# A change to a kernel

A Trainium2 kernel in raw Bass. Each change is traced through the code before it is run; then its result is given, and at the end why.

## The inputs

The reference program's inputs, by name, type and shape:

~~~text
x: float32 [2, 2048, 512]
ctx_1024: float32 [2, 77, 512]
mask_BxS2_ff1: float32 [2, 77]
g_xattn: float32 [2]
g_ffn: float32 [2]
L0_xattn_Wq: float32 [512, 512]
L0_xattn_bq: float32 [512]
L0_xattn_Wk: float32 [512, 512]
L0_xattn_bk: float32 [512]
L0_xattn_Wv: float32 [512, 512]
L0_xattn_bv: float32 [512]
L0_xattn_Wo: float32 [512, 512]
L0_xattn_bo: float32 [512]
L0_ffn_rhs: float32 [512, 512]
L1_xattn_Wq: float32 [1024, 512]
L1_xattn_Wk: float32 [1024, 512]
L1_xattn_Wv: float32 [1024, 512]
L1_xattn_Wo: float32 [512, 1024]
L1_xattn_bo: float32 [512]
L1_ffn_prototypes: float32 [32, 512]
L1_ffn_B: float32 [32, 16, 512]
L1_ffn_A: float32 [32, 512, 16]
L1_ffn_bias: float32 [32, 512]
L1_ffn_temp: float32 []
~~~

## The kernel

This version passes the check below. Parts that the changes do not touch are left out, as marked.

~~~python
from contextlib import ExitStack
import concourse.bass as bass
from concourse import mybir
P = 128
D = 512
FT = D // P
B, T = 2, 2048
TILES = B * T // P
PER_B = T // P
HEADS = 16
KEYS = 77
HK = HEADS * KEYS
# ... lines 13 to 15 left out
PROTOS, RANK = 32, 16
# ... lines 17 to 24 left out
QSC = 2.0 ** -19
OSC = 2.0 ** -14
HS = 2.0 ** 6
WTS = 2.0 ** 5
SLOTS = 6
# ... lines 30 to 32 left out
AX = mybir.AxisListType.X
# ... lines 34 to 38 left out
def build(nc, x, ctx_in, mask, g_xattn, g_ffn, Wq0, bq0, Wk0, bk0, Wv0, bv0, Wo0, bo0, rhs,
          Wq1, Wk1, Wv1, Wo1, bo1, protos, Bw, Aw, biasw, temp, out):
    with ExitStack() as ctx:
        def sb(name, shape, dt=F32):
            return ctx.enter_context(nc.sbuf_tensor(name, shape, dt))
        def sem(name):
            return ctx.enter_context(nc.semaphore(name))
        PS = ctx.enter_context(nc.psum_tensor("PS", [P, 8, 512], F32))
# ... lines 47 to 89 left out
        rests = [None, arena(HK), None]
# ... lines 91 to 101 left out
        rests[2] = arena(D)
# ... lines 103 to 111 left out
        WT = f32kf[:, 2048:2048 + 2 * D].rearrange("p (u f n) -> p u f n", u=2, f=FT)
# ... lines 113 to 129 left out
        rests[0] = f32kf[:, FT * D + kw + vw:FT * D + kw + vw + HK]
# ... lines 131 to 143 left out
        praw = f32kf[:, 7424:7424 + D]
        ident = sb("ident", [P, P])
        sel16 = sb("sel16", [P, P], BF16)
        ones32 = sb("ones32", [P, P])
        e80 = sb("e80", [P, P])
        iota32 = sb("iota32", [P, PROTOS])
        gates = sb("gates", [P, 4])
        tinv = sb("tinv", [P, 1])
        magic = sb("magic", [P, 2])
        half = sb("half", [P, 2])
        mone = sb("mone", [P, 1])
        bias_q = sb("bias_q", [P, 3, 4])
        mk = sb("mk", [P, B, KEYS])
        amx = sb("amx", [P, 6, 8])
        amr = sb("amr", [P, 6, 8])
        amxe = sb("amxe", [P, 4])
        amre = sb("amre", [P, 4])
        sc = sb("sc", [P, 16])
        st = sb("st", [P, 2, 2, 6])
        mv = sb("mv", [P, 2, 2, 2])
        rstd = sb("rstd", [P, 2, 2, 3])
        mx = sb("mx", [P, 2, HEADS])
        smx = sb("smx", [P, 2, 3, HEADS])
        lsb = sb("lsb", [P, 2, 4])
        rt = sb("rt", [P, 2, PROTOS])
        m8 = sb("m8", [P, 8])
        i8 = sb("i8", [P, 8], U32)
        rw = sb("rw", [P, 16])
        x2 = sb("x2", [P, 2])
        oh = sb("oh", [P, 2, PROTOS])
        wt = sb("wt", [P, PROTOS])
        tg = sb("tg", [P, 8])
        def scores_bank(k):
            return PS[:, S_BANK + k, 0:BANK_HEADS[k] * KEYS]
        def by_head(ap):
            return ap.rearrange("p (h k) -> p h k", k=KEYS)
        def scores_parts():
            two = PS[:, S_BANK:S_BANK + 2, 0:6 * KEYS].rearrange("p b (h k) -> p b h k", k=KEYS)
            return [(two, slice(0, 12 * KEYS), slice(0, 12), (2, 6)),
                    (by_head(PS[:, S_BANK + 2, 0:4 * KEYS]), slice(12 * KEYS, HK), slice(12, 16), (4,))]
        def cut(ap, shape):
            return ap.rearrange("p (a b) -> p a b", a=shape[0]) if len(shape) == 2 else ap
        KBlk = [KB.rearrange("p (j b k) -> p j b k", j=tiles_of(l), b=B) for l in range(2)]
        VBlk = VB.rearrange("p (j c) -> p j c", j=8)
        VTl = VT.rearrange("p (j b k) -> p j b k", j=8, b=B)
        s_const = sem("consts_made")
        s_constv = sem("scalar_inputs_used")
        s_x = [sem(f"x_loaded_in_{name}_steps") for name in ("even", "odd")]
        s_hi = sem("weights0_hi")
        s_v_turned = sem("values0_turned")
        s_v_hi = sem("values0_hi")
        s_v_lo = sem("values0_lo")
        s_small = sem("small_inputs_loaded")
        s_ctx = sem("context_loaded")
        s_slot = [sem(f"chunk_slot{i}_loaded") for i in range(SLOTS)]
        s_wq = sem("wq_loaded")
        s_early = sem("experts_loaded")
        s_praw = sem("prototypes_loaded")
        s_bo = sem("bo_loaded")
        s_zero = sem("setup_zeroed")
        s_pad = sem("probs_padded")
        s_cT_ps = sem("context_turned")
        s_cT = sem("context_turned_copied")
        s_turn = sem("chunk_turned")
        s_turned = sem("chunk_turned_copied")
        s_kv_ps = sem("kv_projected")
        s_kv = sem("kv_copied")
        s_am = sem("absmax_per_partition")
        s_amr = sem("absmax_over_partitions")
        s_ame = sem("expert_absmax_per_partition")
        s_amre = sem("expert_absmax_over_partitions")
        s_sc = sem("scales_step")
        s_scale = sem("scales_ready")
        s_escale = sem("expert_scales_ready")
        s_kf_ps = sem("folded_keys_product")
        s_kfh = sem("folded_keys_hi")
        s_kfl = sem("folded_keys_lo")
        s_vb = sem("value_window_filled")
        s_vw_ps = sem("folded_values_product")
        s_vwh = sem("folded_values_hi")
# ... lines 224 to 229 stand in the diff
        s_rq = sem("rhs_step")
        s_pr_ps = sem("prototypes_turned")
        s_pr = sem("prototypes_step")
        s_p2_ps = sem("prototype_norms")
        s_dw = sem("expert_weights_hi")
        s_dwl = sem("expert_weights_lo")
        s_gate = sem("gates_ready")
        L = {}
        for name in ("stats", "mean_var", "var_eps", "rstd", "ln", "ln_hi", "ln_lo", "x_T", "scores", "max",
                     "shifted", "exp", "sum", "inv_sum", "probs", "probs_hi", "probs_lo", "p_T_hi", "p_T_lo", "attn_out",
                     "x_attn", "f_stats", "f_mean_var", "f_var_eps", "f_rstd", "f_ln", "absmax", "lhs_scale",
                     "lhs_inv", "quant", "quant_int", "q_T", "ffn0_out", "ffn0_scaled", "x_ffn0",
                     "q", "q_hi", "q_lo", "pv", "pv_hi", "pv_lo", "scaled_inv", "ln_bias", "f_ln_bias", "quant_scaled", "quant_round", "ffn0_col",
                     "sq_sum", "d_hi", "d_lo", "d_T", "hidden", "dots", "dist_a", "dist_b", "best", "best_at",
                     "route", "gap", "gap_exp", "weighted", "h_hi", "w_hi", "h_lo", "w_lo", "h_T", "ffn1_out",
                     "x_ffn1", "stored"):
            L[name] = sem(name)
        def chunk_list(layer):
            n = tiles_of(layer)
            by_rows = ((Wk0, Wv0, Wq0), (Wk1, Wv1))[layer]
            wo = (Wo0, Wo1)[layer]
            src = [w[P * j:P * j + P, :] for w in by_rows for j in range(n)]
            src += [wo[:, P * j:P * j + P].rearrange("(q p) c -> p q c", p=P) for j in range(n)]
            return src
        chunks0 = 4 * tiles_of(0)
        n_exp = 2 * FT
        first_kv = 2 * tiles_of(0)
        first_link = 9
        units = B * FT
        x_first = 4
        VALUE_BANKS = 5
        LN_AT = B * ROWT - 5
        def values_bank(v):
            return 8 - VALUE_BANKS + v % VALUE_BANKS
        x_rows = x.rearrange("b (t p) d -> p (b t) d", p=P)
        def setup0():
            J, hpt = tiles_of(0), per_tile(0)
            dhd = P // hpt
            chunks = chunk_list(0)
            n_kv = 2 * J
            with nc.Block() as block:
                @block.sync
                def _(sp):
                    sp.dma_start(craw[0:KEYS], ctx_in.rearrange("b k d -> k b d")).then_inc(s_ctx, 16)
                    for c, src in enumerate(chunks):
                        if c >= SLOTS:
                            sp.wait_ge(s_turn, c - SLOTS + 1)
                        dst = ring[:, c % SLOTS, :]
                        if c >= n_kv + J:
                            dst = dst.rearrange("p (q c) -> p q c", q=FT)
                        sp.dma_start(dst, src).then_inc(s_slot[c % SLOTS], 16)
                        if c in (n_kv + J - 1, len(chunks) - 1):
                            k = c // (len(chunks) - 1)
                            tiles = slice(x_first * k, x_first * k + x_first)
                            sp.dma_start(X[:, tiles, :], x_rows[:, tiles, :]).then_inc(s_x[k], 16)
                    sp.dma_start(rraw, rhs.rearrange("(f p) o -> p f o", p=P)).then_inc(s_rhs, 16)
                    sp.wait_ge(L["ln_lo"], 1)
                    sp.dma_start_transpose(xT.rearrange("p w f t -> p (w f) t"),
                                           xs.rearrange("p w d -> p (w d)")).then_inc(L["x_T"], 16)
                @block.gpsimd
                def _(pool):
                    pool.memset(ident[:], 0.0).then_inc(s_const, 1)
                    pool.memset(e80[:], 0.0).then_inc(s_const, 1)
                    pool.memset(sel16[:], 0.0).then_inc(s_const, 1)
                    pool.wait_ge(s_const, 3)
                    pool.affine_select(out=ident[:], in_=ident[:], compare_op=ALU.not_equal, fill=1.0, base=0,
                                       pattern=[[-1, P]], channel_multiplier=1)
                    pool.affine_select(out=e80[:], in_=e80[:], compare_op=ALU.not_equal, fill=1.0,
                                       base=-(HK % P), pattern=[[1, P]], channel_multiplier=P).then_inc(s_const, 1)
                    pool.memset(amx[:], 0.0)
                    pool.memset(amxe[:], 0.0)
                    pool.memset(KB, 0.0).then_inc(s_zero, 1)
                    pool.memset(V0, 0.0).then_inc(s_zero, 1)
                    pool.memset(ones32[:], 1.0)
                    pool.memset(magic[:, 0:1], MAGIC)
                    pool.memset(magic[:, 1:2], -MAGIC)
                    pool.memset(half[:, 0:1], -0.5)
                    pool.memset(half[:, 1:2], 0.5)
                    pool.memset(mone[:], -1.0)
                    pool.iota(iota32[:], [[1, PROTOS]], base=0, channel_multiplier=0,
                              allow_small_or_imprecise_dtypes=True).then_inc(s_zero, 1)
                    pool.wait_ge(s_zero, 3)
                    pool.wait_ge(L["mean_var"], 1)
                    pool.tensor_scalar(rstd[:, 0, 0, 0:1], mv[:, 0, 0, 1:2], EPS, None, ALU.add).then_inc(L["var_eps"], 1)
                    pool.wait_ge(L["var_eps"], 1)
                    pool.tensor_tensor(rstd[:, 0, 0, 1:2], rstd[:, 0, 0, 0:1], half[:, 0:1],
                                       ALU.pow).then_inc(L["rstd"], 1)
                    pool.wait_ge(L["rstd"], 1)
                    pool.tensor_scalar(rstd[:, 0, 0, 2:3], mv[:, 0, 0, 0:1], rstd[:, 0, 0, 1:2], -1.0, ALU.mult,
                                       ALU.mult).then_inc(L["ln_bias"], 1)
                    pool.wait_ge(L["ln_bias"], 1)
                    pool.wait_ge(s_am, 1)
                    pool.partition_all_reduce(amr[:].rearrange("p a b -> p (a b)"), amx[:].rearrange("p a b -> p (a b)"),
                                              P, RMAX).then_inc(s_amr, 1)
                    pool.wait_ge(s_amr, 1)
                    for n in range(2):
                        for item in range(3):
                            row_rest(pool, item, n)
                @block.scalar
                def _(act):
                    act.dma_start(tg[:, 0:2], g_xattn.partition_broadcast(P)).then_inc(s_small, 16)
                    act.dma_start(tg[:, 2:4], g_ffn.partition_broadcast(P)).then_inc(s_small, 16)
                    act.dma_start(tg[:, 4:5], temp.partition_broadcast(P)).then_inc(s_small, 16)
                    act.dma_start(mk[32:33], mask.rearrange("(a b) k -> a b k", a=1)).then_inc(s_small, 16)
                    for k, vec in enumerate((bq0, bk0, bv0)):
                        act.dma_start(bias_q[:, k, :], vec.rearrange("(j p) -> p j", p=P),
                                      allow_slow_non_contiguous=True).then_inc(s_small, 16)
                    act.dma_start(BO, bo0.partition_broadcast(P)).then_inc(s_bo, 16)
                    act.wait_ge(s_small, 16 * 7)
                    act.activation(gates[:], tg[:, 0:4], ACT.Tanh).then_inc(s_gate, 1)
                    act.wait_ge(s_cT_ps, 1)
                    act.copy(cT, PS[:, 0:2, 0:2 * B * KEYS].rearrange("p a (f k) -> p a f k", f=2)).then_inc(s_cT, 1)
                    for c in range(len(chunks)):
                        act.wait_ge(s_turn, c + 1)
                        src = PS[:, G6 + c % 2, :]
                        if 2 <= c < n_kv:
                            act.wait_ge(s_kv_ps, c - 1)
                        if c < n_kv:
                            dst = WT[:, c % 2].rearrange("p f n -> p (f n)")
                        else:
                            dst = WQT0[:, c - n_kv] if c < n_kv + J else WOT0[:, c - n_kv - J]
                        act.copy(dst, src).then_inc(s_turned, 1)
                    act.wait_ge(L["ln_bias"], 1)
                    act.activation(xn, X[:, 0, :], ACT.Identity, bias=rstd[:, 0, 0, 2:3],
                                   scale=rstd[:, 0, 0, 1:2]).then_inc(L["ln"], 1)
                    act.wait_ge(L["ln"], 1)
                    act.activation(xs[:, 0], xn, ACT.Copy, scale=XS).then_inc(L["ln_hi"], 1)
                    act.wait_ge(s_scale, 1)
                    for n, (halves16, raw, k) in enumerate(weights0):
                        act.activation(halves16[:, 0], raw, ACT.Copy, scale=sc[:, k:k + 1]).then_inc(s_hi, 1)
                        if n == 1:
                            for item in range(3):
                                row_piece(act, item, 0)
                    for n, group in enumerate(groups_v):
                        act.wait_ge(s_v_turned, n + 1)
# ... lines 365 to 372 stand in the diff
                def _(pe):
                    def turn(c):
                        pe.wait_ge(s_slot[c % SLOTS], 16 * (c // SLOTS + 1))
                        if c >= 2:
                            pe.wait_ge(s_turned, c - 1)
                        for q in range(FT):
                            mm = pe.transpose(PS[:, G6 + c % 2, P * q:P * q + P], ring[:, c % SLOTS, P * q:P * q + P],
                                              ident[:])
                        mm.then_inc(s_turn, 1)
                    def project(c):
                        pe.wait_ge(s_turned, c + 1)
                        if c >= 2:
                            pe.wait_ge(s_kv, c - 1)
                        for f in range(FT):
                            mm = pe.matmul(PS[:, 4 + c % 2, 0:B * KEYS], WT[:, c % 2, f, :], cT[:, f, :],
                                           start=(f == 0), stop=(f == FT - 1))
                        mm.then_inc(s_kv_ps, 1)
                    pe.wait_ge(s_const, 4)
                    pe.wait_ge(s_ctx, 16)
                    for b in range(B):
                        for f in range(FT):
                            mm = pe.transpose(PS[:, f // 2, B * KEYS * (f % 2) + KEYS * b:B * KEYS * (f % 2) + KEYS * b + KEYS],
                                              craw[0:KEYS, b, P * f:P * f + P], ident[0:KEYS, 0:KEYS])
                    mm.then_inc(s_cT_ps, 1)
                    turn(0)
                    pe.wait_ge(s_cT, 1)
                    for c in range(len(chunks)):
                        if c + 1 < len(chunks):
                            turn(c + 1)
                        if c < n_kv:
                            project(c)
                    pe.wait_ge(s_kv, n_kv)
                    for b in range(B):
                        for p in range(HEADS // 2):
                            j, r = divmod(2 * p, hpt)
                            mm = pe.matmul(PS[:, 3 * b + p // 3, 2 * KEYS * (p % 3):2 * KEYS * (p % 3) + 2 * KEYS],
                                           bias_q[:, 0, j:j + 1].to_broadcast([P, P]),
                                           KBlk[0][:, j, b, KEYS * r:KEYS * r + 2 * KEYS], start=True, stop=True)
                        mm.then_inc(s_row_ps, 1)
                    pe.wait_ge(s_turned, len(chunks))
                    for n, group in enumerate(groups_v):
                        if n >= 2:
                            pe.wait_ge(s_v_lo, n - 1)
                        for m, (b, j, i) in enumerate(group):
                            c = 512 * (FT * b + j) + P * (i - first_row_tile(0, j))
                            mm = pe.transpose(PS[:, G6 + n % 2, P * m:P * m + P], V0[:, c:c + P], ident[:])
                        mm.then_inc(s_v_turned, 1)
                @block.vector
                def _(dve):
                    done = [0]
                    def link(ins):
                        done[0] += 1
                        ins.then_inc(s_sc, 1)
                        dve.wait_ge(s_sc, done[0])
                    def largest(kind, j, src):
                        return dve.tensor_reduce(amx[:, kind, j:j + 1], src, AX, ALU.max, apply_absolute_value=True)
                    def lo_half(n):
                        halves16, raw, k = weights0[n]
                        dve.wait_ge(s_hi, n + 1)
                        dve.scalar_tensor_tensor(halves16[:, 1], raw, sc[:, k:k + 1], halves16[:, 0], ALU.mult,
                                                 ALU.subtract)
                    dve.wait_ge(s_const, 4)
                    for q in range(0, P, 32):
                        dve.memset(sel16[q:q + 1, :], 1.0)
                    dve.wait_ge(s_zero, 2)
                    dve.wait_ge(s_small, 16 * 7)
                    dve.tensor_reduce(amx[:, 5, 0:2], bias_q[:, 1:3, :], AX, ALU.max, apply_absolute_value=True)
                    for c in range(n_kv):
                        dve.wait_ge(s_kv_ps, c + 1)
                        j = c % J
                        src = PS[:, 4 + c % 2, 0:B * KEYS]
                        largest(1 + c // J, j, src)
                        src = src.rearrange("p (b k) -> p b k", b=B)
                        off = 0 if c < J else hpt * KEYS * j - P * first_row_tile(0, j)
                        block_of = KBlk[0] if c < J else V0.rearrange("p (b j c) -> p j b c", b=B, j=J)
                        for r in range(hpt):
                            rows = slice(dhd * r, dhd * r + dhd)
                            ins = dve.tensor_scalar(block_of[rows, j, :, off + KEYS * r:off + KEYS * r + KEYS], src[rows],
                                                    bias_q[rows, 1 + c // J, j:j + 1], None, ALU.add)
                        ins.then_inc(s_kv, 1)
                    dve.wait_ge(s_x[0], 16)
                    dve.bn_stats(st[:, 0, 0, :], X[:, 0, :]).then_inc(L["stats"], 1)
                    dve.wait_ge(L["stats"], 1)
                    dve.bn_aggr(mv[:, 0, 0, :], st[:, 0, 0, :]).then_inc(L["mean_var"], 1)
                    for c in range(2 * J):
                        dve.wait_ge(s_turned, n_kv + c + 1)
                        ins = largest(0, c, WQT0[:, c]) if c < J else largest(3, c - J, WOT0[:, c - J])
                    ins.then_inc(s_am, 1)
                    dve.wait_ge(s_amr, 1)
                    link(dve.tensor_reduce(sc[:, 4:8], amr[:, 0:4], AX, ALU.max))
                    link(dve.tensor_tensor(sc[:, 5:7], sc[:, 5:7], amr[:, 5, 0:2], ALU.add))
                    link(dve.tensor_scalar(sc[:, 4:8], sc[:, 4:8], TINY, None, ALU.max))
                    link(dve.reciprocal(sc[:, 8:12], sc[:, 4:8]))
                    link(dve.tensor_scalar(sc[:, 8:12], sc[:, 8:12], WS, None, ALU.mult))
                    dve.scalar_tensor_tensor(sc[:, 2:3], sc[:, 4:5], float(dhd) ** -0.5 / (XS * QSC * WS * WS), sc[:, 5:6],
                                             ALU.mult, ALU.mult)
                    dve.scalar_tensor_tensor(sc[:, 12:13], sc[:, 8:9], XS * QSC, sc[:, 9:10], ALU.mult, ALU.mult)
                    dve.wait_ge(s_gate, 1)
                    link(dve.scalar_tensor_tensor(sc[:, 3:4], sc[:, 6:7], 1.0 / (PSC * OSC * WS * WS), sc[:, 7:8],
                                                  ALU.mult, ALU.mult))
                    dve.tensor_scalar(sc[:, 3:4], sc[:, 3:4], gates[:, 0:1], None, ALU.mult)
                    dve.scalar_tensor_tensor(sc[:, 13:14], sc[:, 10:11], PSC * OSC, sc[:, 11:12], ALU.mult,
# ... lines 475 to 490 stand in the diff
                    dve.reciprocal(tinv[:], tg[:, 5:6])
        def row_terms(item, rows):
            if item == 2:
                return [(BO[rows], slice(0, D), False)]
            return [(PS[rows, 3 * item:3 * item + 2, 0:6 * KEYS], slice(0, 12 * KEYS), True),
                    (PS[rows, 3 * item + 2, 0:4 * KEYS], slice(12 * KEYS, HK), False)]
        def row_of(item):
            return row[:, item, :] if item < 2 else rowbo
        def halves(ap, two):
            return ap.rearrange("p (a k) -> p a k", a=2) if two else ap
        def row_piece(act, item, n):
# ... lines 502 to 525 stand in the diff
            dst = row_of(item)
            dve.wait_ge(s_row[item], 1)
            if item == 2:
                dve.memset(dst[32:33], 0.0)
            else:
                dve.tensor_scalar(by_head(dst[32:33]), mk[32:33, item:item + 1, :].to_broadcast([1, HEADS, KEYS]),
                                  1.0, NEG, ALU.not_equal, ALU.mult)
        def rhs_absmax(dve):
            dve.wait_ge(s_rhs, 16)
            dve.tensor_reduce(rabs, rraw.rearrange("p f o -> p o f"), AX, ALU.max,
                              apply_absolute_value=True).then_inc(s_rmax, 1)
        def rhs_scales(dve):
            dve.wait_ge(s_rmaxr, 1)
            dve.tensor_scalar(cg, cg, TINY, 1.0 / INT8_MAX, ALU.max, ALU.mult).then_inc(s_rq, 1)
            dve.wait_ge(s_rq, 1)
            dve.reciprocal(rabs, cg).then_inc(s_rq, 1)
            dve.wait_ge(s_rq, 2)
            dve.tensor_scalar(cg, cg, gates[:, 2:3], None, ALU.mult)
            dve.tensor_tensor(rraw, rraw, rabs.unsqueeze(1).to_broadcast([P, FT, D]), ALU.mult).then_inc(s_rq, 1)
        def quantise_rhs(dve):
            dve.wait_ge(s_rq, 3)
            dve.tensor_scalar(rraw, rraw, MAGIC, MAGIC + INT8_MAX, ALU.add, ALU.min).then_inc(s_rq, 1)
            dve.wait_ge(s_rq, 4)
            dve.tensor_scalar(rq, rraw, MAGIC - INT8_MAX, -MAGIC, ALU.max, ALU.add).then_inc(s_rq, 1)
        def setup1():
            J, hpt = tiles_of(1), per_tile(1)
            dhd = P // hpt
            chunks = chunk_list(1)
            n_kv = 2 * J
            l0 = chunks0
            e0 = chunks0
            a0 = e0 + n_exp
            turned_all = a0 + len(chunks)
            kv0 = first_kv
            n0 = TILES
            scaling = float(dhd) ** -0.5
            with nc.Block() as block:
                @block.sync
                def _(sp):
                    sp.dma_start(craw[0:KEYS], ctx_in.rearrange("b k d -> k b d")).then_inc(s_ctx, 16)
                    for c, src in enumerate(chunks):
                        if c >= SLOTS:
                            sp.wait_ge(s_turn, a0 + c - SLOTS + 1)
                        dst = ring[:, (l0 + c) % SLOTS, :]
                        if c >= n_kv:
                            dst = dst.rearrange("p (q c) -> p q c", q=FT)
                        sp.dma_start(dst, src).then_inc(s_slot[(l0 + c) % SLOTS], 16)
                    sp.wait_ge(L["ln_lo"], n0 + 1)
                    sp.dma_start_transpose(xT.rearrange("p w f t -> p (w f) t"),
                                           xs.rearrange("p w d -> p (w d)")).then_inc(L["x_T"], 16)
                @block.gpsimd
                def _(pool):
                    pool.memset(BO, 0.0)
                    pool.memset(KB, 0.0).then_inc(s_zero, 1)
                    pool.memset(VB, 0.0).then_inc(s_zero, 1)
                    pool.wait_ge(s_zero, 5)
                    def fill_window(b, j):
                        off = hpt * KEYS * j - P * first_row_tile(1, j)
                        for r in range(hpt):
                            rows = slice(dhd * r, dhd * r + dhd)
                            last = pool.tensor_copy(VBlk[rows, j, off + KEYS * r:off + KEYS * r + KEYS],
                                                    VTl[rows, j, b, :])
                        last.then_inc(s_vb, 1)
                    for j in range(J):
                        if j == 0:
                            pool.wait_ge(s_ame, 1)
                            pool.partition_all_reduce(amre[:], amxe[:], P, RMAX).then_inc(s_amre, 1)
                            pool.wait_ge(s_amre, 1)
                        pool.wait_ge(s_kv, kv0 + J + j + 1)
                        fill_window(0, j)
                    pool.wait_ge(s_vb, J)
                    for n, kinds in enumerate((slice(0, 2), slice(2, 5))):
                        pool.wait_ge(s_am, n + 2)
                        pool.partition_all_reduce(amr[:, kinds].rearrange("p a b -> p (a b)"),
                                                  amx[:, kinds].rearrange("p a b -> p (a b)"),
                                                  P, RMAX).then_inc(s_amr, 1)
                        pool.wait_ge(s_amr, n + 2)
                    for j in range(J):
                        pool.wait_ge(s_vw_ps, last_row_tile(1, j) + 1)
                        fill_window(1, j)
# ... lines 606 to 615 left out
                def _(act):
                    act.dma_start(praw[0:PROTOS, :], protos).then_inc(s_praw, 16)
                    for c in range(n_exp):
                        act.wait_ge(s_turn, e0 + c + 1)
                        dst = (btf if c < FT else adf)[:, :, P * (c % FT):P * (c % FT) + P]
                        act.copy(dst, PS[:, G6 + c % 2, :].rearrange("p (f n) -> p f n", f=FT)).then_inc(s_turned, 1)
# ... lines 622 to 627 left out
                    act.dma_start(BO[0:1, :], bo1.rearrange("(a d) -> a d", a=1)).then_inc(s_bo, 16)
                    for c in range(len(chunks)):
                        act.wait_ge(s_turn, a0 + c + 1)
                        src = PS[:, G6 + c % 2, :]
                        if c < n_kv:
                            if c >= 2:
                                act.wait_ge(s_kv_ps, kv0 + c - 1)
                            act.copy(WT[:, c % 2].rearrange("p f n -> p (f n)"), src).then_inc(s_turned, 1)
                        else:
                            act.copy(WOT[:, c - n_kv, :], src).then_inc(s_turned, 1)
                        if 10 <= c < 13:
                            if c == 10:
                                act.wait_ge(s_escale, 1)
                            dst, raw, k = ((bt, btf, 8), (ad, adf, 9), (pw, ptf, 10))[c - 10]
                            act.activation(dst[:, 0], raw, ACT.Copy, scale=sc[:, k:k + 1]).then_inc(s_dw, 1)
                        if c == 13:
                            rows = slice(0, 3 * PROTOS)
                            act.activation(bs[rows], bsf[rows], ACT.Copy, scale=sc[rows, 14:15]).then_inc(s_dw, 1)
                    act.wait_ge(s_scale, 2)
                    act.wait_ge(s_dwl, 1)
                    for u in range(units):
# ... lines 649 to 651 left out
                        act.activation(Kf[:, b, 0, f, 0:12 * KEYS].rearrange("p (a k) -> p a k", a=2),
                                       PS[:, k0:k0 + 2, 0:6 * KEYS], ACT.Copy, scale=sc[:, 0:1]).then_inc(s_kfh, 1)
                        act.activation(Kf[:, b, 0, f, 12 * KEYS:HK], PS[:, k0 + 2, 0:4 * KEYS], ACT.Copy,
                                       scale=sc[:, 0:1]).then_inc(s_kfh, 1)
                    act.wait_ge(s_scale, 3)
                    for v in range(B * ROWT):
                        b, i = divmod(v, ROWT)
                        act.wait_ge(s_vw_ps, v + 1)
                        act.activation(Vw[:, b, 0, i, :], PS[:, values_bank(v), :], ACT.Copy,
                                       scale=sc[:, 1:2]).then_inc(s_vwh, 1)
                        if v == LN_AT + 2:
                            act.wait_ge(L["ln_bias"], n0 + 1)
                            act.activation(xn, X[:, 0, :], ACT.Identity, bias=rstd[:, 0, 0, 2:3],
                                           scale=rstd[:, 0, 0, 1:2]).then_inc(L["ln"], 1)
                            act.wait_ge(L["ln"], n0 + 1)
                            act.activation(xs[:, 0], xn, ACT.Copy, scale=XS).then_inc(L["ln_hi"], 1)
                @block.tensor
                def _(pe):
                    def turn(c, src):
                        if a0 + c >= 2:
                            pe.wait_ge(s_turned, a0 + c - 1)
                        for q in range(FT):
                            mm = pe.transpose(PS[:, G6 + c % 2, P * q:P * q + P], src[:, P * q:P * q + P], ident[:])
# ... lines 675 to 727 left out
                    def score_row(b):
# ... lines 729 to 735 left out
                        mm.then_inc(s_row_ps, 1)
                    pe.wait_ge(s_bo, 32)
# ... lines 738 to 753 left out
                def _(dve):
                    done = [first_link]
                    def link(ins):
                        done[0] += 1
                        ins.then_inc(s_sc, 1)
                        dve.wait_ge(s_sc, done[0])
                    def largest(kind, j, src):
                        return dve.tensor_reduce(amx[:, kind, j:j + 1], src, AX, ALU.max, apply_absolute_value=True)
                    dve.wait_ge(s_zero, 4)
                    prototypes(dve)
                    for c in range(n_kv):
                        dve.wait_ge(s_kv_ps, kv0 + c + 1)
                        j = c % J
                        src = PS[:, 4 + c % 2, 0:B * KEYS].rearrange("p (b k) -> p b k", b=B)
                        if c >= J:
                            dst = VTl[:, j]
                            ins = dve.tensor_copy(dst, src)
                        else:
                            for r in range(hpt):
                                rows = slice(dhd * r, dhd * r + dhd)
                                dst = KBlk[1][rows, j, :, KEYS * r:KEYS * r + KEYS]
                                ins = dve.tensor_copy(dst, src[rows])
                        ins.then_inc(s_kv, 1)
# ... lines 777 to 779 left out
                        else:
# ... lines 781 to 783 left out
                            ins = largest(0, j, wqn[:, j, :])
                            if j == J - 1:
                                ins.then_inc(s_am, 1)
# ... lines 787 to 794 left out
                    dve.tensor_scalar(sc[:, 2:3], sc[:, 2:3], scaling / (WS * XS), None, ALU.mult).then_inc(s_scale, 1)
                    for u in range(units):
# ... lines 797 to 810 left out
                        if u == 3:
                            dve.wait_ge(s_bo, 32)
                            dve.tensor_reduce(amx[:, 4, 0:1], BO, AX, ALU.max, apply_absolute_value=True).then_inc(s_am, 1)
                        if u == 5:
# ... lines 815 to 822 left out
                            dve.tensor_scalar(sc[:, 3:4], sc[:, 3:4], 1.0 / (WS * PSC), gates[:, 1:2],
                                              ALU.mult, ALU.mult).then_inc(s_scale, 1)
# ... lines 825 to 842 left out
        def expert_weights(dve, link, c):
            if c in (2, 3, 4, 5):
# ... lines 845 to 849 left out
                ins = dve.tensor_reduce(amxe[0:raw.shape[0], c - 2:c - 1], raw, AX, ALU.max,
                                        apply_absolute_value=True)
                if c == 5:
                    ins.then_inc(s_ame, 1)
# ... lines 854 to 864 left out
            if 12 <= c < 15:
                dst, src, k = ((bt, btf, 8), (ad, adf, 9), (pw, ptf, 10))[c - 12]
                dve.wait_ge(s_dw, c - 11)
                ins = dve.scalar_tensor_tensor(dst[:, 1].rearrange("p f n -> p (f n)"), src.rearrange("p f n -> p (f n)"),
                                               sc[:, k:k + 1], dst[:, 0].rearrange("p f n -> p (f n)"), ALU.mult,
                                               ALU.subtract)
            if c == 15:
                lo = slice(PROTOS, 2 * PROTOS)
# ... lines 873 to 876 left out
        def loop(layer):
# ... lines 878 to 924 left out
            with nc.Block() as block:
                @block.gpsimd
                def _(pool):
# ... lines 928 to 953 left out
                    def route(at):
                        n = [0]
                        def link(ins):
                            n[0] += 1
                            ins.then_inc(L["route"], 1)
# ... lines 959 to 1004 left out
                def _(act):
                    def layernorm(at, k, stage, dst, used):
# ... lines 1007 to 1009 left out
                        act.activation(dst, X[:, at.n, :], ACT.Identity, bias=rstd[:, k, at.u, 2:3],
                                       scale=rstd[:, k, at.u, 1:2]).then_inc(L[stage + "ln"], 1)
                    def ln_hi(at):
                        after(act, "ln", at)
                        after(act, "x_T", at, back=1, per=16)
                        act.activation(xs[:, 0], xn, ACT.Copy, scale=XS).then_inc(L["ln_hi"], 1)
# ... lines 1016 to 1019 left out
                    def exponentials(at):
                        after(act, "shifted", at)
                        act.activation(PROB[at.u], PROB[at.u], ACT.Exp, scale=sc[:, 2:3]).then_inc(L["exp"], 1)
                    def quant_scaled(at):
                        after(act, "lhs_inv", at)
                        after(act, "quant_int", at, back=1)
                        act.activation(xq, xf, ACT.Copy, scale=lsb[:, at.u, 2:3]).then_inc(L["quant_scaled"], 1)
# ... lines 1027 to 1032 left out
                    def q_hi(at):
                        after(act, "scores", at, back=1)
                        after(act, "q", at)
                        act.activation(qT16[:, 0].rearrange("p j t -> p (j t)"), QT, ACT.Copy,
                                       scale=QSC).then_inc(L["q_hi"], 1)
                    def pv_hi(at):
                        after(act, "attn_out", at, back=1)
                        after(act, "pv", at)
                        act.activation(oT16[:, 0].rearrange("p j t -> p (j t)"), OT, ACT.Copy,
                                       scale=OSC).then_inc(L["pv_hi"], 1)
                    def scale_ffn0(at):
                        after(act, "x_ffn0", at, back=1)
                        after(act, "ffn0_out", at)
                        act.activation(dq, FFN0, ACT.Copy, scale=lsb[:, at.u, 1:2]).then_inc(L["ffn0_scaled"], 1)
                    def gap_exp(at):
                        after(act, "gap", at)
                        act.activation(rw[:, 7:8], rw[:, 6:7], ACT.Exp, scale=tinv[:, 0:1]).then_inc(L["gap_exp"], 1)
                    def h_hi(at):
# ... lines 1051 to 1053 left out
                        act.activation(hs[:, 2 * D:2 * D + 2 * PROTOS].rearrange("p (c n) -> p c n", c=2),
                                       wt[:].unsqueeze(1).to_broadcast([P, 2, PROTOS]), ACT.Copy,
                                       scale=WTS).then_inc(L["w_hi"], 1)
                    def d_hi(at):
                        after(act, "f_ln", at)
                        after(act, "d_T", at, back=1, per=16)
                        act.activation(ds[:, 0], xf, ACT.Copy, scale=XS).then_inc(L["d_hi"], 1)
# ... lines 1061 to 1233 left out
                def _(dve):
                    def statistics(at, k, stage, src):
                        if src:
                            after(dve, src, at, alone=True)
# ... lines 1238 to 1254 left out
                    def shift_scores(at):
                        after(dve, "scores", at)
                        for src, cols, heads, shape in scores_parts():
                            ins = dve.tensor_reduce(cut(mx[:, at.u, heads], shape), src, AX, ALU.max)
                        ins.then_inc(L["max"], 1)
                        after(dve, "max", at)
                        after(dve, "probs_lo", at, back=PROB_BUFS)
                        for src, cols, heads, shape in scores_parts():
                            o = PROB[at.u][:, cols]
# ... lines 1264 to 1266 left out
                            ins = dve.tensor_tensor(o, src, m, ALU.subtract)
                        ins.then_inc(L["shifted"], 1)
# ... lines 1269 to 1299 left out
                    def h_lo(at):
# ... lines 1301 to 1303 left out
                        hi, lo = (slice(2 * D + k * PROTOS, 2 * D + (k + 1) * PROTOS) for k in (1, 2))
# ... lines 1305 to 1378 left out
                def _(sp):
                    def turn(out, halves, name):
                        sp.dma_start_transpose(out, halves).then_inc(L[name], 16)
# ... lines 1382 to 1459 left out
~~~

## The check

Each version is built for the chip and then run in the instruction-level simulator with its race detector on. The run must end, and the outputs must be finite and agree with the reference within bounds. A version can fail by a data race, a semaphore race, a deadlock, NaN or inf, wrong values, a read of memory that it has not written, or a refusal by the build. The simulator fills memory that was never written with NaN and refuses most reads of bytes that still belong to an earlier tile.

## Change 1, to the kernel above

~~~diff
--- before.py
+++ after.py
@@ -224,6 +224,7 @@
         s_vwl = sem("folded_values_lo")
         s_row_ps = sem("score_row_product")
         s_row = [sem(f"row{i}_step") for i in range(3)]
+        s_row_whole = sem("whole_rows")
         s_rhs = sem("rhs_loaded")
         s_rmax = sem("rhs_absmax")
         s_rmaxr = sem("rhs_absmax_over_partitions")
@@ -365,8 +366,8 @@
                         act.activation(V16[:, 0, 4 * n:4 * n + len(group), :].rearrange("p n d -> p (n d)"),
                                        PS[:, G6 + n % 2, 0:P * len(group)], ACT.Copy,
                                        scale=sc[:, 10:11]).then_inc(s_v_hi, 1)
-                    for item in range(3):
-                        row_piece(act, item, 1)
+                        if 2 <= n < 5:
+                            row_piece(act, n - 2, 1)
                     for item in range(3):
                         row_piece(act, item, 2)
                 @block.tensor
@@ -475,16 +476,19 @@
                                              ALU.mult).then_inc(s_scale, 1)
                     dve.wait_ge(L["ln_hi"], 1)
                     dve.scalar_tensor_tensor(xs[:, 1], xn, XS, xs[:, 0], ALU.mult, ALU.subtract).then_inc(L["ln_lo"], 1)
+                    dve.wait_ge(s_scale, 1)
+                    for item in range(3):
+                        row_whole(dve, item)
                     lo_half(0)
                     lo_half(1)
+                    for item in range(3):
+                        row_mask(dve, item)
                     lo_half(2)
                     for n, group in enumerate(groups_v):
                         dve.wait_ge(s_v_hi, n + 1)
                         lo, hi = (V16[:, w, 4 * n:4 * n + len(group), :].rearrange("p n d -> p (n d)") for w in (1, 0))
                         dve.scalar_tensor_tensor(lo, PS[:, G6 + n % 2, 0:P * len(group)], sc[:, 10:11], hi, ALU.mult,
                                                  ALU.subtract).then_inc(s_v_lo, 1)
-                    for item in range(3):
-                        row_mask(dve, item)
                     link(dve.tensor_scalar(tg[:, 5:6], tg[:, 4:5], -1.0, None, ALU.mult))
                     link(dve.tensor_tensor(tg[:, 5:6], tg[:, 5:6], tg[:, 4:5], ALU.max))
                     link(dve.tensor_scalar(tg[:, 5:6], tg[:, 5:6], 0.1, None, ALU.max))
@@ -502,24 +506,28 @@
             dst = row_of(item)
             rows = slice((0, 64, 96)[n], P)
             if n == 0:
-                if item < 2:
-                    act.wait_ge(s_row_ps, item + 1)
-                else:
-                    act.wait_ge(s_bo, 16)
+                act.wait_ge(s_row_whole, item + 1)
                 k = 12 + item // 2
                 for src, cols, two in row_terms(item, rows):
-                    act.activation(halves(dst[:, cols], two), src, ACT.Copy, scale=sc[:, k:k + 1])
-                rows = slice(64, P)
-                for src, cols, two in row_terms(item, rows):
-                    ins = act.activation(halves(rests[item][rows, cols], two), src, ACT.Copy, scale=sc[rows, k:k + 1])
+                    ins = act.activation(halves(dst[:, cols], two), src, ACT.Copy, scale=sc[:, k:k + 1])
             else:
                 act.wait_ge(s_row[item], 2 * n)
                 ins = act.copy(dst[rows], rests[item][rows])
             ins.then_inc(s_row[item], 1)
+        def row_whole(dve, item):
+            rows, k = slice(64, P), 12 + item // 2
+            if item < 2:
+                dve.wait_ge(s_row_ps, item + 1)
+            else:
+                dve.wait_ge(s_bo, 16)
+            for src, cols, two in row_terms(item, rows):
+                ins = dve.tensor_scalar(halves(rests[item][rows, cols], two), src, sc[rows, k:k + 1], None, ALU.mult)
+            ins.then_inc(s_row_whole, 1)
         def row_rest(pool, item, n):
             dst, rest = row_of(item), rests[item]
             rows = slice((64, 96)[n], P)
             pool.wait_ge(s_row[item], 2 * n + 1)
+            pool.wait_ge(s_row_whole, item + 1)
             pool.tensor_tensor(rest[rows], rest[rows], dst[rows], ALU.subtract).then_inc(s_row[item], 1)
             pool.wait_ge(s_row[item], 2 * n + 2)
         def row_mask(dve, item):
~~~

### Trace

1. The hunks in order.
- Semaphore names: one new semaphore, `s_row_whole`.
- ScalarE in setup0: `row_piece(act, item, 1)` moves into the `groups_v` loop at n = 2, 3, 4.
- VectorE in setup0: after `ln_lo` come `dve.wait_ge(s_scale, 1)` and three `row_whole` calls. `row_mask` moves from after the value groups to between `lo_half(1)` and `lo_half(2)`.
- Helpers: the n = 0 branch of `row_piece` waits on `s_row_whole` and loses its writes to `rests`. `row_whole` makes those writes on VectorE from PSUM banks 0 to 5 or `BO`. `row_rest` gains a wait on `s_row_whole`.

2. Does moving the n = 1 pieces lose any of them? It needs `groups_v` to have at least 5 groups; its definition is left out. `bias_q[:, k, :]` holds 4 columns filled by `"(j p) -> p j"`, so J = 4, hpt = 4, and each j spans 308 rows. The row tiles per j are 0-2, 2-4, 4-7 and 7-9, that is 3 + 3 + 4 + 3 = 13, or 26 over both b. One group writes `PS[:, G6 + n % 2, P * m:P * m + P]` in a 512-column bank, so it holds at most 4 tiles. That makes at least 7 groups, and n reaches 4. Items 0, 1 and 2 each get their piece once.

3. `s_row[item]` by hand. Piece 0 on ScalarE gives 1. `row_rest` n = 0 waits for 1 and gives 2. Piece 1 waits `2 * n` = 2 and gives 3. `row_rest` n = 1 waits for 3 and gives 4. Piece 2 waits for 4 and gives 5. The increments alternate strictly between two engines, each behind a wait on the previous value. The mask's wait for 1 can only be met by the first increment. `s_row_whole` is incremented by VectorE alone, once per item, on that item's last instruction, so 1, 2, 3 are unambiguous.

4. Can the new waits form a cycle?
- VectorE's `row_whole` needs `s_scale` 1 (its own earlier increment), `s_row_ps` 1 and 2, and `s_bo` 16. TensorE issues the row products after `pe.wait_ge(s_kv, n_kv)`, before any value transpose, and needs nothing from the row helpers. The `BO` load is early on ScalarE's queue.
- VectorE then waits `s_hi` 1 and 2. ScalarE produces both before its pieces 0, whose waits `s_row_whole` 1, 2, 3 are already supplied.
- `row_mask` waits for `s_row[0..2]` ≥ 1, produced by pieces 0, which precede the third `s_hi`. `lo_half(2)` follows the mask and needs `s_hi` 3, which ScalarE reaches without VectorE's mask.
- At group n = 2, ScalarE has already issued `s_v_hi` 3 when it waits for `s_row[0]` ≥ 2. GpSimd supplies that from `s_row[0]` 1 and `s_row_whole` 1. At n = 3 and 4 it needs `s_row[1]` and `s_row[2]` at 2, which GpSimd reaches before its first n = 1 wait (`s_row[0]` ≥ 3).
- TensorE group n waits for `s_v_lo` n - 1, needing only earlier groups.
No cycle is left among these.

5. Is the scalar ready? `sc[rows, k:k+1]` uses k = 12 for items 0 and 1, and 13 for item 2. `sc[:, 12:13]` is written before the linked instruction for column 3; `sc[:, 13:14]` carries `.then_inc(s_scale, 1)`. The Trainium skill's VectorE page warns that a same-engine read of a just-written scalar is stale without a semaphore. The added `dve.wait_ge(s_scale, 1)` supplies it.

6. PSUM sharing between VectorE and ScalarE. The skill's PSUM page says that two engines on one bank and quadrant collide, reads against reads included. Item 0 reads `PS[rows, 0:2]` and bank 2; item 1 reads banks 3 to 5. ScalarE's item 0 starts at `s_row_whole` 1, when VectorE has finished banks 0-2 and may be in 3-5. ScalarE's item 1 starts at 2, when VectorE has gone on to `BO` in SBUF. TensorE may write banks 3-5 for b = 1 while VectorE reads 0-2, which are different banks; item 1 waits for `s_row_ps` 2. The value groups use `G6 + n % 2`, whose constant is left out; the row banks' relation to it is unchanged by the edit. Distinct banks throughout what is edited.

7. Removed waits: ScalarE no longer waits on `s_row_ps` or `s_bo` itself. VectorE waits on each before the instruction whose completion ScalarE waits for, so the order carries through `s_row_whole`.

8. `rests` is now written earlier. Could a buffer sharing those bytes still be in use? The arena lines are left out. Before, ScalarE wrote `rests` after its first two `weights0` activations; now those two are unordered with the write, while VectorE already waits for `ln_hi` and `s_scale`. Their raws are also read by `lo_half(0)` and `lo_half(1)`, which were unordered against the former ScalarE writes, so sharing would already have raced. Their outputs `halves16[:, 0]` are read by the same `lo_half` calls, so they too are separate from `rests`.

9. Readers of `rests`: GpSimd now waits for both `s_row[item]` and `s_row_whole` item + 1 before its in-place subtract. ScalarE's copy follows the subtract by `s_row[item]` 2. All 64 rows and both column parts are written: 0 to 924 and 924 to 1232 for items 0 and 1, all 512 columns for item 2.

10. Operand legality. `tensor_scalar` takes one tensor from PSUM and a per-partition scalar from SBUF, everything starting at partition 64. Shapes agree: [64, 2, 462] into `halves(..., True)`, then [64, 308]. The output is in SBUF. The form `(..., scalar, None, op)` matches the printed key projection. Nothing to refuse.

11. The mask written early: `dst[32:33]` is written after piece 0 has filled all 128 rows. Later ScalarE pieces write `dst[64:]` and `dst[96:]`, and GpSimd reads `dst[64:]` and `dst[96:]`. Row 32 keeps the mask. `mk` was covered by `s_small` 112 earlier on VectorE.

12. Values: the remainder is still product minus its rounded first part. VectorE and ScalarE both compute in fp32, and a plain product by the same `sc` column gives the first part and the rest consistent to within rounding.

13. Forecast: no fault found. The riskiest new access is VectorE's read of banks 0-5 beside ScalarE's; `act.wait_ge(s_row_whole, item + 1)` closes it, and GpSimd's waits cover the subtract. The version should pass; the left-out arena and `groups_v` lines carry what doubt remains.

Verdict before the run: it passes the check (chance of passing: 93 in 100).

### Result

The version passed the check.

## Why change 1 passed

A near version failed with a data race:

~~~text
RaceCondition: Single-core race (core 0)
READ(sc) without proper synchronization with prior op WRITE(sc) which is DVE instruction #65, but this READ is only synchronized with DVE instructions through #63.
Prior Instruction I-533 : DVE TensorScalarPtr out=[dt.float32@sc_set+13:[[16, 128], [1, 1]]] in=[dt.float32@sc_set+10:[[16, 128], [1, 1]], 2, dt.float32@sc_set+11:[[16, 128], [1, 1]]] op0=AluOpType.mult reverse0=False op1=AluOpType.mult reverse1=False apply_transpose=False is_tensor_scalar_addr=False is_scalar_tensor_tensor=True is_tensor_tensor_scan=False negate_second_output=False  update:S[scales_ready]++1
[cut]
~~~

From that version to this one:

~~~diff
--- before.py
+++ after.py
@@ -477,4 +477,5 @@
                     dve.wait_ge(L["ln_hi"], 1)
                     dve.scalar_tensor_tensor(xs[:, 1], xn, XS, xs[:, 0], ALU.mult, ALU.subtract).then_inc(L["ln_lo"], 1)
+                    dve.wait_ge(s_scale, 1)
                     for item in range(3):
                         row_whole(dve, item)
@@ -506,8 +507,5 @@
             rows = slice((0, 64, 96)[n], P)
             if n == 0:
-                if item < 2:
-                    act.wait_ge(s_row_ps, item + 1)
-                else:
-                    act.wait_ge(s_bo, 16)
+                act.wait_ge(s_row_whole, item + 1)
                 k = 12 + item // 2
                 for src, cols, two in row_terms(item, rows):
~~~

The easiest place to break is VectorE reading a scale it has just written. `row_whole(dve, 2)` uses `sc[rows, 13:14]`, written by the instruction that ends `.then_inc(s_scale, 1)`. The last `link` wait before it covers the column 3 product; a `tensor_scalar` on column 3 and then the column 13 write follow unwaited. `dve.wait_ge(L["ln_hi"], 1)` does not help: on ScalarE `ln_hi` is produced before `act.wait_ge(s_scale, 1)`. The added `dve.wait_ge(s_scale, 1)` closes the gap.

The near version lacks it. Its message names the write of `sc_set+13` with `update:S[scales_ready]++1` as DVE #65, and a read synchronised only through #63. The gap of two matches the code: #63 is the linked column 3 product, #64 the `tensor_scalar` that multiplies column 3 by the gate, and #65 the column 13 write. The reader is cut off, but `row_whole` for item 2 is the only printed read of column 13 that is not behind a wait on `s_scale`.

The message faults the read for want of synchronisation, and the Trainium skill's VectorE page says that the DRAIN does not make a same-engine read after write safe, while a semaphore does. That page also measured that one intervening VectorE instruction removes the stale read, and several stand between here; the race detector still asks for the semaphore.

The second differing line, `act.wait_ge(s_row_whole, item + 1)`, keeps ScalarE and VectorE off the same row banks. Without it, both could start on one `s_row_ps` value and read the same banks at once, which the PSUM page calls a collision. The printed message does not show that; it was not run separately.

On a chip. No chip run of this version is shown, and a pass in the simulator leaves that open.

The trace in hindsight. The forecast was right. Step 5 decided it: it singled out column 13 and closed the read with the added `dve.wait_ge(s_scale, 1)`, the fault of the near run. Recounted: 13 tiles per batch give 26, so at least 7 groups; parts of 924 and 308 columns; `s_row` reaching 5. Step 13 called the bank reads riskiest; the near run's message concerns the scalar instead. Steps 2, 6 and 8 rested on left-out lines for `groups_v`, `G6` and the arenas; the pass settles for the simulator that those clash in nothing it checks.

To carry over. When work moved to VectorE reads a per-partition scalar that VectorE wrote shortly before, find the semaphore wait that covers that exact write, not an earlier one. When two engines come to read the same PSUM banks, check that one waits for the other.
